# A change to a kernel

A Trainium2 kernel in raw Bass. Each change is traced through the code before it is run; then its result is given, and at the end why.

## The inputs

From the reference program:

~~~python
kernel_name = 'mk_gnn_resnorm_d2_gnn_r8_6b7390'
~~~

The reference program's inputs, by name, type and shape:

~~~text
x: float32 [1250, 512]
src: int32 [21250]
dst: int32 [21250]
edge_weight: float32 [21250]
node_vec1: float32 [1250, 1]
L0_gnn_f_w1: float32 [64, 16]
L0_gnn_f_b1: float32 [16]
L0_gnn_f_w2: float32 [16, 16]
L0_gnn_f_b2: float32 [16]
L0_gnn_s1_w: float32 [4, 16, 512]
L0_gnn_s1_b: float32 [4, 512]
L0_gnn_b1_w: float32 [4, 16, 512]
L0_gnn_b1_b: float32 [4, 512]
L0_gnn_wq: float32 [4, 512, 512]
L0_gnn_bq: float32 [4, 512]
L0_gnn_wk: float32 [4, 512, 512]
L0_gnn_bk: float32 [4, 512]
L0_gnn_wv: float32 [4, 512, 512]
L0_gnn_bv: float32 [4, 512]
L0_gnn_wo: float32 [4, 512, 512]
L0_gnn_bo: float32 [4, 512]
L0_gnn_s2_w: float32 [4, 16, 512]
L0_gnn_s2_b: float32 [4, 512]
L0_gnn_b2_w: float32 [4, 16, 512]
L0_gnn_b2_b: float32 [4, 512]
L0_gnn_m_w1: float32 [4, 512, 512]
L0_gnn_m_b1: float32 [4, 512]
L0_gnn_m_w2: float32 [4, 512, 512]
L0_gnn_m_b2: float32 [4, 512]
L1_gnn_weight: float32 [512, 512]
~~~

## The kernel

This version passes the check below. Parts that the changes do not touch are left out, as marked.

~~~python
from contextlib import ExitStack
import concourse.bass as bass
from concourse import mybir
ALU = mybir.AluOpType
ACT = mybir.ActivationFunctionType
AX = mybir.AxisListType
F32 = mybir.dt.float32
F32R = mybir.dt.float32r
BF16 = mybir.dt.bfloat16
F16 = mybir.dt.float16
I32 = mybir.dt.int32
P = 128
N = 1250
NT = -(-N // P)
NP = NT * P
LAST = N - (NT - 1) * P
D = 512
KT = D // P
H = 4
DH = D // H
LAYERS = 4
C16 = 16
FREQS = 32
EPS = 1e-5
SCALE = float(DH) ** -0.5
ABSENT = -1e30
E = 21250
GK = 3
GE = GK * P
NG = -(-E // GE)
WIN = 32
CHUNK_G = 4
NCH = NG // CHUNK_G
SBUFS = 4
AHEAD = SBUFS - 1
UNROLL_G = 2 * CHUNK_G
# ... lines 37 to 39 left out
GROUPS = NT // 2
PAIR = 2 * P
SLOTS = 6
STACK = SLOTS * C16 + 3
S1, S2, B1, B2, BV, BO, MB2 = range(7)
KINDS, CKINDS = 7, 4
BIAS_ROWS = 3 * LAYERS * KT
BIG = 3.0e38
# ... lines 48 to 53 stand in the diff
PI_IN = 3.1415925
WT_ROUNDS = ((0, 4), (4, 8), (8, NT))
ROUNDS = (
    [(0, d) for d in (0, 1, 2, 3)],
    [(0, d) for d in (4, 5, 6, 7)],
    [(0, 8), (0, 9), (1, 8), (1, 9)],
    [(1, d) for d in (0, 1, 2, 3)],
# ... lines 61 to 71 stand in the diff
    wo_ready=H * NT, x_added=H * NT,
    bn_done=2 * NT, centered=2 * NT, inverted=H * NT, var_eps=2 * NT, h_ready=2 * GROUPS, h_relu=2 * GROUPS, h_split=2 * GROUPS,
    m2_ready=NT, x_mlp=NT,
    piece_hi=4 * H + 2 * KT, piece_split=4 * H + 2 * KT, pads_zero=3,
    bias_cur=1,
)
def build(nc, T, out):
    ctx = ExitStack()
    with ctx:
        def sb(name, shape, dt, c=ctx):
            return c.enter_context(nc.sbuf_tensor(name, shape, dt))
# ... lines 83 to 88 stand in the diff
        cstack = sb("cstack", [STACK, NP], BF16)
        stacks = sb("stacks_sb", [STACK, KINDS, D], BF16)
        bias_all = sb("bias_all", [P, 3, LAYERS, KT], F32)
# ... lines 92 to 105 left out
        fcol_i = sb("fcol_i", [64, 1], I32)
        oT_hi = sb("oT_hi", [P, PAIR], F32R)
        oT_lo = sb("oT_lo", [P, PAIR], F32R)
        with ExitStack() as prep:
            row_raw = sb("row_raw", [KINDS + CKINDS * C16, LAYERS * D], F32, prep)
            row_part = [sb(f"row_part{i}", [KINDS + CKINDS * C16, LAYERS * D], BF16, prep) for i in range(3)]
        with ExitStack() as fin:
# ... lines 113 to 120 stand in the diff
            with ExitStack() as late:
                cpart = [sb(f"cpart{i}", [C16, NP], BF16, late) for i in range(3)]
            sin_a = sb("sin_a", [64, NP], F32, prep)
            sin_b = sb("sin_b", [64, NP], F32, prep)
            hcond = sb("hcond", [33, NP], F32, prep)
# ... lines 126 to 139 stand in the diff
            y2 = sb("y2", [P, 2, D], F32, mlp)
            mw_hi = [sb("mw1_hi", [P, KT, D], F32R, mlp)]
            mw_lo = [sb("mw1_lo", [P, KT, D], F32R, mlp)]
        with ExitStack() as fin:
# ... lines 144 to 189 stand in the diff
            return ps[:, b * 512 + lo:b * 512 + hi]
        S = {name: sem(name) for name in PER}
        piece_in = [sem(f"piece_in{i}") for i in range(2)]
        stacks1_in, stacks2_in = sem("stacks1_in"), sem("stacks2_in")
        noise_in, f_in, bias_in, x_in, edge_in = (sem(n) for n in ("noise_in", "f_in", "bias_in", "x_in", "edge_in"))
        pre_set, rows_in, row_parts, stack_out, stack_zero = (sem(n) for n in ("pre_set", "rows_in", "row_parts", "stack_out", "stack_zero"))
        rchain, dchain, sin_ready, emb_ready, hraw, hexp, hsilu = (sem(n) for n in ("rchain", "dchain", "sin_ready", "emb_ready", "hraw", "hexp", "hsilu"))
        cond_raw, cond_hi, cond_parts, cstack_in, iota_set = (sem(n) for n in ("cond_raw", "cond_hi", "cond_parts", "cstack_in", "iota_set"))
        table_zero, edges_ready, edges_turned, eplan = (sem(n) for n in ("table_zero", "edges_ready", "edges_turned", "eplan"))
        flag_read = sem("flag_read")
        a_dist, a_onehot = sem("a_dist"), sem("a_onehot")
        e_win, e_parts, e_onehot, e_sum, e_added, e_chain = (sem(n) for n in ("e_win", "e_parts", "e_onehot", "e_sum", "e_added", "e_chain"))
# ... lines 202 to 207 stand in the diff
        pool_passed, dve_passed, act_passed = sem("pool_passed"), sem("dve_passed"), sem("act_passed")
        z_ready, z_hi_done, z_split, pad_zero = (sem(n) for n in ("z_ready", "z_hi_done", "z_split", "pad_zero"))
        wt_in = [sem(f"wt_in{i}") for i in range(3)]
        wt_turned, wt_hi_done, wt_split, agg_ready, agg_added, res_ready = (sem(n) for n in ("wt_turned", "wt_hi_done", "wt_split", "agg_ready", "agg_added", "res_ready"))
        stored = [sem(f"stored{i}") for i in range(2)]
# ... lines 213 to 225 stand in the diff
            return slice(c * PAIR, (c + 1) * PAIR)
        NCHUNKS = ((0, 512), (512, 1024), (1024, NP))
        def round_view(PT, n, r):
# ... lines 229 to 232 left out
            j, d = ROUNDS[r][0]
# ... lines 234 to 253 stand in the diff
            sp.dma_start(out[j * P:j * P + n, :], res[0:n, j % 2, :]).then_inc(stored[j % 2], 16)
        block = ctx.enter_context(nc.Block())
        @block.sync
        def _(sp):
            for s in counted:
                sp.sem_inc(s, START)
            sp.wait_ge(pre_set, 1)
            sp.dma_start(sin_a[:, 0:N], T["node_vec1"].rearrange("n o -> o n").broadcast_to([64, N])).then_inc(noise_in, 16)
# ... lines 262 to 290 left out
            for i, part in enumerate(WEIGHT_PART):
                for k in range(CKINDS):
                    sp.dma_start(w_stack[i, :, k].rearrange("j l d -> j (l d)"),
                                 row_part[part][KINDS + k * C16:KINDS + (k + 1) * C16, :]).then_inc(stack_out, 16)
            for part in range(3):
                sp.dma_start(b_stack[part].rearrange("k l d -> k (l d)"), row_part[part][0:KINDS, :]).then_inc(stack_out, 16)
            sp.wait_ge(tables_done, 1)
            sp.dma_start(w_dram.rearrange("t p n -> p t n"), CW[:, 1]).then_inc(w_stored, 16)
# ... lines 299 to 304 stand in the diff
                                 w_stack[:, :, w, bass.ds(l, 1), :].rearrange("i j k o d -> (i j) k (o d)")).then_inc(loaded, 16)
                    sp.dma_start(stacks[SLOTS * C16:STACK, b, :],
# ... lines 307 to 340 stand in the diff
                    sp.wait_ge(wt_turned, 3 * (j - 2))
                sp.dma_start(prob[:, j % 3, 0:N], w_dram[j]).then_inc(wt_in[j % 3], 16)
# ... lines 343 to 349 left out
        def _(pool):
# ... lines 351 to 391 left out
            with pool.Fori(0, LAYERS) as l:
                def wait(name, n):
                    pool.wait_ge(S[name], START + l * PER[name] + n)
# ... lines 395 to 403 left out
                def rest(n):
                    wait("piece_hi", n + 1)
                    raw, hi, lo = piece_parts(n)
                    pool.tensor_tensor(lo, raw, hi.bitcast(F32), ALU.subtract).then_inc(S["piece_split"], 1)
# ... lines 408 to 412 left out
                def h_rest(c, half_):
                    wait("h_relu", 2 * c + half_ + 1)
                    pool.tensor_tensor(hT_lo[:, c % 2, 2 * half_:2 * half_ + 2, :], h32[:, half_],
                                       hT_hi[:, c % 2, 2 * half_:2 * half_ + 2, :].bitcast(F32), ALU.subtract)\
                        .then_inc(S["h_split"], 1)
# ... lines 418 to 427 stand in the diff
                for b in range(3):
                    pool.memset(prob[:, b, N:NP], 0.0).then_inc(S["pads_zero"], 1)
                norm(0)
                norm(1)
                for h in range(H):
# ... lines 433 to 443 left out
                    if h < H - 1:
# ... lines 445 to 451 stand in the diff
                    h_rest(c, 0)
# ... lines 453 to 459 stand in the diff
                rsqrt(3 * NT - 2)
            pool.wait_ge(S["m2_ready"], START + LAYERS * NT)
            pool.memset(prob[:, :, N:NP], 0.0).then_inc(pad_zero, 1)
# ... lines 463 to 469 left out
        def _(act):
# ... lines 471 to 495 left out
            for t in range(NT):
# ... lines 497 to 500 left out
                if t >= 2:
# ... lines 502 to 507 stand in the diff
                def y_hi_(n):
                    t = n % NT
                    wait("y_turned", n + 1)
                    act.activation(yT_hi[:, :, nt(t)], bank(5 + n % 2).rearrange("p (k c) -> p k c", k=KT),
                                   ACT.Copy).then_inc(S["y_hi"], 1)
                def qk_hi_(h, c):
                    wait("qk_ready", GROUPS * h + c + 1)
                    b = qk_bank(h, c)
# ... lines 516 to 530 stand in the diff
                    if r == 0:
                        wait("o_ready", GROUPS * h + g)
                    o, i = round_view(PT_hi, n, r)
                    act.activation(o, i, ACT.Copy).then_inc(S["pt_hi"], 1)
                def o_hi_(h, g):
                    wait("o_ready", GROUPS * h + g + 1)
                    wait("wo_ready", NT * h + 2 * g)
                    act.activation(oT_hi[:], bank(7, 0, PAIR), ACT.Copy).then_inc(S["o_hi"], 1)
                def relu(c, half_):
# ... lines 540 to 545 left out
                    for i in range(2):
                        t = 2 * half_ + i
                        for o in (h32[:, half_, i, :], hT_hi[:, c % 2, t, :]):
# ... lines 549 to 582 stand in the diff
                        i = NT * h + 2 * g + 2
# ... lines 584 to 586 left out
                        for r in range(5):
                            pt_hi_(h, g, r)
                            if last and more:
# ... lines 590 to 609 stand in the diff
                        y_hi_(NT + 2 * c + 2)
                    relu(c, 1)
                    if c < GROUPS - 1:
# ... lines 613 to 619 stand in the diff
            for t in range(NT):
                act.wait_ge(x1_turned, t + 1)
                act.activation(yT_hi[:, :, nt(t)], bank(5 + t % 2).rearrange("p (k c) -> p k c", k=KT), ACT.Copy)\
                   .then_inc(x1_hi, 1)
                if t:
                    act.wait_ge(z_ready, t)
                    act.activation(z_hi[:, t - 1, :], bank(3 + (t - 1) % 2), ACT.Copy).then_inc(z_hi_done, 1)
# ... lines 627 to 637 left out
        def _(dve):
# ... lines 639 to 702 left out
            def window(c, first):
                off = eT[:, 1, :, first].rearrange("p b g -> p g b")
# ... lines 705 to 750 left out
            with dve.Else():
                with dve.Fori(0, NT) as s:
                    with dve.Fori(0, NG) as g:
                        for b in range(GK):
# ... lines 755 to 766 left out
                            for k in range(2):
                                dst = CW[:, k, bass.ds(s, 1), :].rearrange("p o n -> p (o n)")
# ... lines 769 to 771 left out
            def absences(t):
                if t >= 2:
                    dve.wait_ge(mask_done, t - 1)
                dve.tensor_scalar(absent[:, t % 2, :], CW[:, 0, t, :], 0.0, ABSENT, ALU.is_equal, ALU.mult).then_inc(mask_in, 1)
            dve.wait_ge(x_in, 32)
            absences(0)
            for t in range(NT):
                if t + 1 < NT:
                    absences(t + 1)
                if t < NT - 1:
# ... lines 782 to 788 stand in the diff
                    dve.bn_aggr(mv[:, t, :], bn[:, t % 2, :]).then_inc(S["stats_ready"], 1)
            dve.wait_ge(mask_done, NT)
            with dve.Fori(0, LAYERS) as l:
                def wait(name, n):
                    dve.wait_ge(S[name], START + l * PER[name] + n)
# ... lines 794 to 825 left out
                def y_lo_(n):
                    wait("y_hi", n + 1)
                    dve.tensor_tensor(yT_lo[:, :, nt(n % NT)], bank(5 + n % 2).rearrange("p (k c) -> p k c", k=KT),
                                      yT_hi[:, :, nt(n % NT)].bitcast(F32), ALU.subtract).then_inc(S["y_split"], 1)
                def qk_lo_(h, c):
                    wait("qk_hi", GROUPS * h + c + 1)
                    b = qk_bank(h, c)
                    for i, (hi, lo) in enumerate(((q_hi, q_lo), (k_hi, k_lo))):
                        m = dve.scalar_tensor_tensor(out=lo[:, pair(c)], in0=bank(b, i * PAIR, (i + 1) * PAIR),
# ... lines 835 to 852 stand in the diff
                    wait("exped", i + 1)
# ... lines 854 to 862 left out
                    dve.tensor_tensor(lo, i, hi.bitcast(F32), ALU.subtract).then_inc(S["pt_split"], 1)
# ... lines 864 to 872 left out
                def add_mlp(t):
                    wait("m2_ready", t + 1)
                    dve.tensor_tensor(x[:, t, :], bank(4 + 3 * (t % 2)), x[:, t, :], ALU.add).then_inc(S["x_mlp"], 1)
                for t in range(2):
# ... lines 877 to 900 stand in the diff
                        i = NT * h + 2 * g + 2
# ... lines 902 to 904 left out
                        for r in range(5):
                            pt_lo_(h, g, r)
                            if r == 0 and last and not more:
# ... lines 908 to 915 stand in the diff
                                add_wo(h, 2 * g - 2 + r // 2)
# ... lines 917 to 929 left out
                    if h < H - 1:
                        mask(NT * (h + 1))
# ... lines 932 to 938 stand in the diff
                add_wo(H - 1, NT - 2)
# ... lines 940 to 1027 left out
        def _(pe):
            def mm(o, a, b, start, stop):
                return pe.matmul(o, a, b, start=start, stop=stop)
            def mm3(o, a_hi, a_lo, b_hi, b_lo, start, stop):
                mm(o, a_hi, b_hi, start, False)
                mm(o, a_hi, b_lo, False, False)
                return mm(o, a_lo, b_hi, False, stop)
# ... lines 1035 to 1074 left out
            with pe.Else():
                with pe.Fori(0, NT) as s:
                    with pe.Fori(0, NG) as g:
                        for b in range(GK):
                            step = s * NG * GK + g * GK + b
                            pe.wait_ge(g_onehot, step + 1)
                            pe.wait_ge(g_chain, START + 3 * step)
                            for lo, hi in ((0, 512), (512, 1024), (1024, N)):
                                mm(ps[:, lo:hi], oh_src[:], oh_dst[:, 0, lo:hi], True, True)
                                for part in range(3):
                                    m = mm(ps[:, 1536 + lo:1536 + hi], oh_src[:], oh_dst[:, 1 + part, lo:hi],
                                           part == 0, part == 2)
                            m.then_inc(g_sum, 1)
# ... lines 1088 to 1094 stand in the diff
                    wait(*m_last[0])
                    m_last[0] = (name, n)
# ... lines 1097 to 1112 left out
                def turn_y(n):
# ... lines 1114 to 1118 left out
                    if n in (NT, NT + 1):
                        wait("pt_split", PER["pt_split"] - 1 + n - NT)
                    else:
                        wait("y_split", max(n - 1, 0))
                    y = y1[:, n % 3, :] if n < NT else y2[:, n % 2, :]
# ... lines 1124 to 1163 stand in the diff
                        if b in (0, 2, 3):
                            wait("masked", i if b == 2 else max(i - 1, 0))
                        lo, hi = max(b * 512, (i % 2) * N), min((b + 1) * 512, (i % 2 + 1) * N)
                        off = (i % 2) * N
# ... lines 1168 to 1176 left out
                def turn(h, g, r):
# ... lines 1178 to 1180 left out
                    if n < 2:
# ... lines 1182 to 1202 stand in the diff
                    t = 2 * g + j
                    take_m("x_added", NT * h + t + 1)
# ... lines 1205 to 1211 stand in the diff
                    mm3(bank(7), oT_hi[:, cols], oT_lo[:, cols], wo_hi[:], wo_lo[:], h > 0, True).then_inc(S["wo_ready"], 1)
                def hidden(c, half_):
                    n = 2 * c + half_
                    if c:
                        wait("h_relu", n - 1)
# ... lines 1217 to 1223 stand in the diff
                            m = mm3(bank(2 + half_, i * PAIR, (i + 1) * PAIR), mw_hi[0][:, k, nt(t)], mw_lo[0][:, k, nt(t)],
                                    yT_hi[:, k, pair(c)], yT_lo[:, k, pair(c)], k == 0, k == KT - 1)
                    m.then_inc(S["h_ready"], 1)
                def mlp_out(t):
# ... lines 1228 to 1230 left out
                    elif t:
                        wait("x_mlp", t - 1)
# ... lines 1233 to 1239 stand in the diff
                        m = mm3(o, hT_hi[:, c % 2, k, nt(j)], hT_lo[:, c % 2, k, nt(j)], mw_hi[1][:, k, :], mw_lo[1][:, k, :],
                                False, k == KT - 1)
                    m.then_inc(S["m2_ready"], 1)
                pe.wait_ge(stacks1_in, l * 16 * 2 + 16 * 2)
                cond(0)
# ... lines 1245 to 1263 stand in the diff
                        t = 2 * g + 2
                        if g:
                            out_heads(h, g - 1)
                        for r in range(5):
# ... lines 1268 to 1272 left out
                            elif last:
                                if r == 0:
                                    cond(NT)
                                if r == 4:
# ... lines 1277 to 1284 stand in the diff
                    if more:
                        wait("qk_split", GROUPS * (h + 2))
                        scores_a(h + 1, 0, 0)
                        scores_a(h + 1, 0, 1)
# ... lines 1289 to 1295 stand in the diff
                project(H - 1, GROUPS - 1, 0)
# ... lines 1297 to 1367 left out
def kernel(**inputs):
# ... lines 1369 to 1374 left out
    T = {name: nc.dram_tensor(f"in_{name}_dram", a.shape, _mybir.dt.from_np(a.dtype), kind="ExternalInput").ap()
# ... lines 1376 to 1380 left out
~~~

## The check

Each version is built for the chip and then run in the instruction-level simulator with its race detector on. The run must end, and the outputs must be finite and agree with the reference within bounds. A version can fail by a data race, a semaphore race, a deadlock, NaN or inf, wrong values, a read of memory that it has not written, or a refusal by the build. The simulator fills memory that was never written with NaN and refuses most reads of bytes that still belong to an earlier tile. The race detector takes semaphore waits and drains, with what follows from them, as order. Queue order serves between TensorE's matmuls and transposes, except in the row-tile case below; on another engine it does not order a compute instruction's write after an earlier compute instruction's read, whatever the distance. It also counts as data races, when nothing orders them, two engines on one PSUM bank and 32-partition quadrant, reads included; two matmuls from different row tiles of one tiling mode into one bank and quadrant; and two Pool instructions in which different Q7 cores both read or both write the same 16 partitions, the cores being counted from each operand's start partition. A wait on an engine's compute instruction covers its earlier compute instructions. Most reads of SBUF or PSUM bytes last written under another tensor's name are refused, padding included.

## Change 1, to the kernel above

~~~diff
--- before.py
+++ after.py
@@ -48,6 +48,7 @@
 COND_PART = (0, 0, 0, 1, 1, 2)
 WEIGHT_PART = (0, 1, 2, 0, 1, 0)
 START = NT
+CW_TAIL = 2 * NT * N - (4 * NP + 2 * KT * NP + 4 * NP)
 TWO_PI = 6.283185307179586
 TURN = (6.28125, 2029.0 / 2 ** 20, TWO_PI - 6.28125 - 2029.0 / 2 ** 20)
 MAGIC = 1.5 * 2 ** 23
@@ -61,11 +62,17 @@
     [(1, d) for d in (4, 5, 6, 7)],
 )
 assert NT == 10 and NG % UNROLL_G == 0 and UNROLL_G % SBUFS == 0
+LBUFS = 4
+assert H * NT % LBUFS == 0
+QKO = KT
+MLP1 = QKO + 3 * H
+MLP2 = MLP1 + KT
+JOBS = ("v0", "v1", "qk0", "v2", "v3", "qk1", "v4", "v5", "qk2", "v6", "v7", "qk3", "v8", "qk4", "v9")
 PER = dict(
     cond_ready=2 * NT, stats_ready=2 * NT, rstd_ready=2 * NT, y_ready=2 * NT, y_turned=2 * NT,
     y_hi=2 * NT, y_split=2 * NT,
     qk_ready=H * GROUPS, qk_hi=H * GROUPS, qk_split=H * GROUPS,
-    v_ready=H * GROUPS, v_hi=H * GROUPS, v_split=H * GROUPS,
+    v_ready=NT, v_hi=NT, v_split=NT,
     scores_ready=H * NT, masked=H * NT, exped=H * NT, recip_ready=H * NT, probs_ready=H * NT,
     turned=H * GROUPS * 5, pt_hi=H * GROUPS * 5, pt_split=H * GROUPS * 5,
     o_ready=H * GROUPS, o_hi=H * GROUPS, o_split=H * GROUPS,
@@ -83,6 +90,7 @@
         def sem(name):
             return ctx.enter_context(nc.semaphore(name))
         w_dram = nc.dram_tensor("w_table", [NT, P, N], F32).ap()
+        l_dram = nc.dram_tensor("l_table", [NT, P, N], F32).ap()
         w_stack = nc.dram_tensor("w_stack", [SLOTS, C16, CKINDS, LAYERS, D], BF16).ap()
         b_stack = nc.dram_tensor("b_stack", [3, KINDS, LAYERS, D], BF16).ap()
         ident = sb("ident", [P, P], F32)
@@ -113,8 +121,8 @@
             lw_hi = sb("lw_hi", [P, KT, D], F32R, fin)
             lw_lo = sb("lw_lo", [P, KT, D], F32R, fin)
         piece = sb("piece", [P, 2, D], F32)
-        wqkv_hi = sb("wqkv_hi", [P, 3, KT, DH], F32R)
-        wqkv_lo = sb("wqkv_lo", [P, 3, KT, DH], F32R)
+        wqk_hi = sb("wqk_hi", [P, 2, KT, DH], F32R)
+        wqk_lo = sb("wqk_lo", [P, 2, KT, DH], F32R)
         wo_hi = sb("wo_hi", [P, D], F32R)
         wo_lo = sb("wo_lo", [P, D], F32R)
         with ExitStack() as prep:
@@ -126,14 +134,10 @@
             cpart32 = sb("cpart32", [C16, NP], F32, prep)
         x = sb("x", [P, NT, D], F32)
         with ExitStack() as fin:
-            z_hi = sb("z_hi", [P, NT, D], F32R, fin)
-            with ExitStack() as early:
-                x0 = sb("x0", [P, NT, D], F32, early)
-            z_lo = sb("z_lo", [P, NT, D], F32R, fin)
-            lw_raw = sb("lw_raw", [P, KT, D], F32, fin)
+            x0 = sb("x0", [P, NT, D], F32, fin)
         with ExitStack() as tables:
             CW = sb("CW", [P, 2, NT, N], F32, tables)
-        L = sb("L", [P, NT, N], F32)
+        Lr = sb("Lr", [P, LBUFS, NP], F32)
         yT_hi = sb("yT_hi", [P, KT, NP], F32R)
         yT_lo = sb("yT_lo", [P, KT, NP], F32R)
         with ExitStack() as mlp:
@@ -144,46 +148,57 @@
             res = sb("res", [P, 2, D], F32, fin)
         q_hi = sb("q_hi", [P, NP], F32R)
         q_lo = sb("q_lo", [P, NP], F32R)
-        with ExitStack() as edges:
-            eT = sb("eT", [P, 4, GK, NG + UNROLL_G], F32, edges)
-            wres = sb("wres", [P, GK, NG], F32, edges)
-            wpart = sb("wpart", [P, 3, NG, GK], BF16, edges)
-            iota_h = sb("iota_h", [P, NP], F16, edges)
-            grow = sb("grow", [1, 2, NG], F32, edges)
-            grow_i = sb("grow_i", [1, NG + 1], I32, edges)
-            viol = sb("viol", [1, 1], F32, edges)
-            with ExitStack() as load:
-                iota_i = sb("iota_i", [P, NP], I32, load)
-                bias_rows = sb("bias_rows", [BIAS_ROWS, P], F32, load)
-                src_i = sb("src_i", [NG, GE], I32, load)
-                dst_i = sb("dst_i", [NG, GE], I32, load)
-                ef = sb("ef", [NG, 4, GE], F32, load)
-                gcol = sb("gcol", [NG, 2], F32, load)
-            with ExitStack() as full:
-                oh_src = sb("oh_src", [P, P], BF16, full)
-                oh_dst = sb("oh_dst", [P, 4, N], BF16, full)
-            win = sb("win", [P, 2, CHUNK_G * GK, 4, WIN], BF16, edges)
-            onehot = sb("onehot", [P, SBUFS, GK, NP], BF16, edges)
-            dist = sb("dist", [P, 2, NP], F16, edges)
-        with ExitStack() as tables:
-            lnt = sb("lnt", [P, 2, N], F32, tables)
-            absent = sb("absent", [P, 2, N], F32, tables)
         k_hi = sb("k_hi", [P, NP], F32R)
         k_lo = sb("k_lo", [P, NP], F32R)
+        with ExitStack() as prep:
+            behind_tables = sb("behind_tables", [P, CW_TAIL], F32, prep)
+            with ExitStack() as edges:
+                eT = sb("eT", [P, 4, GK, NG + UNROLL_G], F32, edges)
+                wres = sb("wres", [P, GK, NG], F32, edges)
+                wpart = sb("wpart", [P, 3, NG, GK], BF16, edges)
+                iota_h = sb("iota_h", [P, NP], F16, edges)
+                grow = sb("grow", [1, 2, NG], F32, edges)
+                grow_i = sb("grow_i", [1, NG + 1], I32, edges)
+                viol = sb("viol", [1, 1], F32, edges)
+                with ExitStack() as load:
+                    iota_i = sb("iota_i", [P, NP], I32, load)
+                    bias_rows = sb("bias_rows", [BIAS_ROWS, P], F32, load)
+                    src_i = sb("src_i", [NG, GE], I32, load)
+                    dst_i = sb("dst_i", [NG, GE], I32, load)
+                    ef = sb("ef", [NG, 4, GE], F32, load)
+                    gcol = sb("gcol", [NG, 2], F32, load)
+                with ExitStack() as full:
+                    oh_src = sb("oh_src", [P, P], BF16, full)
+                    oh_dst = sb("oh_dst", [P, 4, N], BF16, full)
+                win = sb("win", [P, 2, CHUNK_G * GK, 4, WIN], BF16, edges)
+                onehot = sb("onehot", [P, SBUFS, GK, NP], BF16, edges)
+                dist = sb("dist", [P, 2, NP], F16, edges)
+            with ExitStack() as tables:
+                lnt = sb("lnt", [P, 2, N], F32, tables)
+                absent = sb("absent", [P, 2, N], F32, tables)
         with ExitStack() as mlp:
             hT_hi = sb("hT_hi", [P, 2, KT, PAIR], F32R, mlp)
             hT_lo = sb("hT_lo", [P, 2, KT, PAIR], F32R, mlp)
             h32 = sb("h32", [P, 2, 2, PAIR], F32, mlp)
             mw_hi.append(sb("mw2_hi", [P, KT, D], F32R, mlp))
             mw_lo.append(sb("mw2_lo", [P, KT, D], F32R, mlp))
-            y1 = sb("y1", [P, 3, D], F32, mlp)
-        v_hi = sb("v_hi", [P, NT, DH], F32R)
-        v_lo = sb("v_lo", [P, NT, DH], F32R)
+        with ExitStack() as fin:
+            z_hi = sb("z_hi", [P, NT, D], F32R, fin)
+            z_lo = sb("z_lo", [P, NT, D], F32R, fin)
+        v_hi = sb("v_hi", [P, NT, D], F32R)
+        v_lo = sb("v_lo", [P, NT, D], F32R)
+        with ExitStack() as start_of_layer:
+            wv_hi = sb("wv_hi", [P, KT, D], F32R, start_of_layer)
+            wv_lo = sb("wv_lo", [P, KT, D], F32R, start_of_layer)
+        with ExitStack() as fin:
+            lw_raw = sb("lw_raw", [P, KT, D], F32, fin)
         with ExitStack() as fin:
             WT_hi = sb("WT_hi", [P, 2, NT, P], F32R, fin)
             WT_lo = sb("WT_lo", [P, 2, NT, P], F32R, fin)
         PT_hi = sb("PT_hi", [P, NT, PAIR], F32R)
         PT_lo = sb("PT_lo", [P, NT, PAIR], F32R)
+        with ExitStack() as start_of_layer:
+            y1 = sb("y1", [P, 3, D], F32, start_of_layer)
         prob = sb("prob", [P, 3, NP], F32)
         ps = ctx.enter_context(nc.psum_tensor("ps", [P, 8 * 512], F32))
         def bank(b, lo=0, hi=512):
@@ -202,6 +217,8 @@
         g_chain, g_onehot, g_sum, g_added = (sem(n) for n in ("g_chain", "g_onehot", "g_sum", "g_added"))
         tables_done, w_stored, mask_in, mask_ln, mask_done = (sem(n) for n in ("tables_done", "w_stored", "mask_in", "mask_ln", "mask_done"))
         x0_in = sem("x0_in")
+        l_stored = sem("l_stored")
+        l_in = [sem(f"l_in{i}") for i in range(LBUFS)]
         lw_in, lw_turned, lw_hi_done, lw_split = (sem(n) for n in ("lw_in", "lw_turned", "lw_hi_done", "lw_split"))
         fchain, fstats, frstd, x1_ready, x1_turned, x1_hi, x1_split = (sem(n) for n in ("fchain", "fstats", "frstd", "x1_ready", "x1_turned", "x1_hi", "x1_split"))
         fvar, x0_bn = sem("fvar"), sem("x0_bn")
@@ -213,13 +230,10 @@
         counted = [*S.values(), e_sum, e_chain, g_chain, a_dist, a_onehot]
         def t_bank(n):
             return 5 + n % 2
-        def v_bank(h, c):
-            return 7 if c else t_bank(PER["turned"] // H * h + 1)
+        def job_bank(name):
+            return (7, 2)[JOBS.index(name) % 2]
         def qk_bank(h, c):
-            return 2 + c % 3 if h else (2, 7)[c % 2]
-        def v_slot(h, g, r):
-            c = r + (1 if h else 2)
-            return c if g == 0 and c < GROUPS else None
+            return 2 + c % 3 if h else job_bank(f"qk{c}")
         def nt(t):
             return slice(t * P, (t + 1) * P)
         def pair(c):
@@ -234,20 +248,23 @@
             return PT[:, d:d + 4, j * P:(j + 1) * P], b.rearrange("p (d c) -> p d c", d=4)
         def pieces(h, g, r):
             if h == H - 1 and g == GROUPS - 1:
-                return {0: [4 * H], 1: [4 * H + 1], 3: [4 * H + 2], 4: [4 * H + 3]}.get(r, [])
-            if r == 1 and g == 0 and h:
-                return [4 * h + 3]
-            if r == 1 and 0 < g < 4 and h < H - 1:
-                return [4 * (h + 1) + g - 1]
+                return {0: [MLP1], 1: [MLP1 + 1], 3: [MLP1 + 2], 4: [MLP1 + 3]}.get(r, [])
+            if r == 1 and g == 0:
+                return [QKO + 3 * h + 2]
+            if r == 1 and 0 < g < 3 and h < H - 1:
+                return [QKO + 3 * (h + 1) + g - 1]
             return []
         def piece_parts(n):
             raw = piece[:, n % 2, :]
-            if n >= 4 * H:
-                which, t = divmod(n - 4 * H, KT)
+            if n < QKO:
+                return raw, wv_hi[:, n, :], wv_lo[:, n, :]
+            if n >= MLP1:
+                which, t = divmod(n - MLP1, KT)
                 return raw, mw_hi[which][:, t, :], mw_lo[which][:, t, :]
-            if n % 4 == 3:
+            what = (n - QKO) % 3
+            if what == 2:
                 return raw, wo_hi[:], wo_lo[:]
-            return raw.rearrange("p (t n) -> p t n", t=KT), wqkv_hi[:, n % 4], wqkv_lo[:, n % 4]
+            return raw.rearrange("p (t n) -> p t n", t=KT), wqk_hi[:, what], wqk_lo[:, what]
         def store(sp, j):
             n = P if j < NT - 1 else LAST
             sp.wait_ge(res_ready, j + 1)
@@ -299,6 +316,12 @@
             sp.wait_ge(w_stored, 16)
             sp.wait_ge(stack_zero, 1)
             sp.wait_ge(stack_out, 16 * (SLOTS * CKINDS + 3))
+            for t in range(NT):
+                sp.wait_ge(mask_done, t + 1)
+                sp.dma_start(l_dram[t], CW[:, 0, t, :]).then_inc(l_stored, 16)
+            sp.wait_ge(l_stored, 16 * NT)
+            for i in range(LBUFS):
+                sp.dma_start(Lr[:, i, 0:N], l_dram[i]).then_inc(l_in[i], 16)
             with sp.Fori(0, LAYERS) as l:
                 def load_stacks(w, b, loaded):
                     sp.dma_start(stacks[0:SLOTS * C16, w, :],
@@ -307,34 +330,36 @@
                                  b_stack[:, b, bass.ds(l, 1), :].rearrange("i k o d -> i k (o d)")).then_inc(loaded, 16)
                 def load_piece(n):
                     sp.wait_ge(S["piece_split"], START + l * PER["piece_split"] + max(n - 1, 0))
-                    if n < 4 * H:
-                        h, what = divmod(n, 4)
-                        if what < 3:
-                            w = T[("L0_gnn_wq", "L0_gnn_wk", "L0_gnn_wv")[what]]
+                    dst = piece[:, n % 2, :]
+                    if QKO <= n < MLP1:
+                        h, what = divmod(n - QKO, 3)
+                        if what < 2:
+                            w = T[("L0_gnn_wq", "L0_gnn_wk")[what]]
                             src = w[bass.ds(l, 1), :, h * DH:(h + 1) * DH].rearrange("o (t p) n -> p (o t) n", p=P)
-                            dst = piece[:, n % 2, :].rearrange("p (t n) -> p t n", t=KT)
+                            dst = dst.rearrange("p (t n) -> p t n", t=KT)
                         else:
                             src = T["L0_gnn_wo"][bass.ds(l, 1), h * DH:(h + 1) * DH, :].rearrange("o p n -> p (o n)")
-                            dst = piece[:, n % 2, :]
                     else:
-                        which, t = divmod(n - 4 * H, KT)
-                        src = T[("L0_gnn_m_w1", "L0_gnn_m_w2")[which]][bass.ds(l, 1), t * P:(t + 1) * P, :].rearrange("o p n -> p (o n)")
-                        dst = piece[:, n % 2, :]
+                        name, t = ("L0_gnn_wv", n) if n < QKO else (("L0_gnn_m_w1", n - MLP1) if n < MLP2 else ("L0_gnn_m_w2", n - MLP2))
+                        src = T[name][bass.ds(l, 1), t * P:(t + 1) * P, :].rearrange("o p n -> p (o n)")
                     sp.dma_start(dst, src).then_inc(piece_in[n % 2], 16)
                 sp.wait_ge(S["v_ready"], START + l * PER["v_ready"])
                 load_stacks(slice(S1, CKINDS, 2), slice(S1, BV + 1, 2), stacks1_in)
-                for n in range(4):
+                for n in range(QKO + 2):
                     load_piece(n)
                 sp.wait_ge(S["m2_ready"], START + l * NT)
                 load_stacks(slice(S2, CKINDS, 2), slice(S2, BO + 1, 2), stacks2_in)
                 sp.dma_start(stacks[SLOTS * C16:STACK, MB2:KINDS, :],
                              b_stack[:, MB2:KINDS, bass.ds(l, 1), :].rearrange("i k o d -> i k (o d)")).then_inc(stacks2_in, 16)
-                for n in range(4, PER["piece_split"]):
+                for n in range(QKO + 2, PER["piece_split"]):
                     load_piece(n)
             sp.wait_ge(S["masked"], START + LAYERS * PER["masked"])
-            sp.dma_start(lw_raw[:], T["L1_gnn_weight"].rearrange("(t p) d -> p t d", p=P)).then_inc(lw_in, 16)
+            for i in range(LBUFS):
+                sp.wait_ge(l_in[i], 16 * (LAYERS * H * NT // LBUFS + 1))
             sp.dma_start(x0[:, 0:NT - 1, :], T["x"][0:(NT - 1) * P, :].rearrange("(t p) d -> p t d", p=P)).then_inc(x0_in, 16)
             sp.dma_start(x0[0:LAST, NT - 1, :], T["x"][(NT - 1) * P:N, :]).then_inc(x0_in, 16)
+            sp.wait_ge(S["o_ready"], START + LAYERS * PER["o_ready"])
+            sp.dma_start(lw_raw[:], T["L1_gnn_weight"].rearrange("(t p) d -> p t d", p=P)).then_inc(lw_in, 16)
             sp.wait_ge(pad_zero, 1)
             for j in range(NT):
                 if j >= 3:
@@ -418,10 +443,10 @@
                 wait("h_relu", 0)
                 settled()
                 pool.tensor_copy(bias[:], bias_all[:, :, bass.ds(l, 1), :].rearrange("p k o t -> p k (o t)")).then_inc(S["bias_cur"], 1)
-                for n in range(2):
+                for n in range(QKO):
                     rest(n)
                 rsqrt(NT - 1)
-                for n in range(2, 4):
+                for n in range(QKO, QKO + 2):
                     rest(n)
                 wait("y_turned", NT)
                 settled()
@@ -445,7 +470,7 @@
                         norm(NT * (h + 1))
                         norm(NT * (h + 1) + 1)
                 for n in range(2):
-                    rest(4 * H + KT + n)
+                    rest(MLP2 + n)
                 rsqrt(2 * NT - 2)
                 rsqrt(2 * NT - 1)
                 for c in range(GROUPS):
@@ -453,7 +478,7 @@
                     h_rest(c, 1)
                     if c == 0:
                         for n in range(2, KT):
-                            rest(4 * H + KT + n)
+                            rest(MLP2 + n)
                     if c:
                         for t in (2 * c - 2, 2 * c - 1):
                             rsqrt(2 * NT + t)
@@ -502,6 +527,7 @@
                     act.wait_ge(mask_done, t - 1)
                 act.activation(lnt[:, t % 2, :], CW[:, 0, t, :], ACT.Ln, bias=tiny[:]).then_inc(mask_ln, 1)
             act.wait_ge(w_stored, 16)
+            act.wait_ge(l_stored, 16 * NT)
             with act.Fori(0, LAYERS) as l:
                 def wait(name, n):
                     act.wait_ge(S[name], START + l * PER[name] + n)
@@ -516,15 +542,16 @@
                     act.activation(q_hi[:, pair(c)], bank(b, 0, PAIR), ACT.Identity, bias=bias[:, 0, h:h + 1])
                     act.activation(k_hi[:, pair(c)], bank(b, PAIR, 512), ACT.Identity, bias=bias[:, 1, h:h + 1])\
                        .then_inc(S["qk_hi"], 1)
-                def v_hi_(h, c):
-                    wait("v_ready", GROUPS * h + c + 1)
-                    act.activation(v_hi[:, 2 * c:2 * c + 2, :], bank(v_bank(h, c), 0, PAIR).rearrange("p (t c) -> p t c", t=2),
-                                   ACT.Copy).then_inc(S["v_hi"], 1)
+                def v_hi_(t):
+                    wait("v_ready", t + 1)
+                    act.activation(v_hi[:, t, :], bank(job_bank(f"v{t}")), ACT.Copy).then_inc(S["v_hi"], 1)
                 def exp(i):
                     wait("masked", i + 1)
                     buf = prob[:, i % 3, 0:N]
                     act.activation(buf, buf, ACT.Exp, bias=nmax[:, i % 4:i % 4 + 1], scale=-1.0,
                                    accum_out=rsum[:, i % 4:i % 4 + 1]).then_inc(S["exped"], 1)
+                    wait("masked", i + 1)
+                    act.dma_start(Lr[:, i % LBUFS, 0:N], l_dram[(i + LBUFS) % NT]).then_inc(l_in[i % LBUFS], 16)
                 def pt_hi_(h, g, r):
                     n = (GROUPS * h + g) * 5 + r
                     wait("turned", n + 1)
@@ -549,34 +576,34 @@
                             m = act.activation(o, bank(2 + half_, i * PAIR, (i + 1) * PAIR), ACT.Relu, bias=bias[:, 2, t:t + 1])
                     m.then_inc(S["h_relu"], 1)
                 def piece_hi(n):
-                    if n >= 4 * H:
-                        if n < 4 * H + KT:
-                            wait("masked", H * NT)
-                        else:
-                            wait("o_ready", H * GROUPS)
-                    elif n % 4 < 3:
-                        wait(("qk_ready", "qk_ready", "v_ready")[n % 4], GROUPS * (n // 4))
+                    if n < QKO:
+                        wait("o_ready", 0)
+                    elif n >= MLP2:
+                        wait("o_ready", H * GROUPS)
+                    elif n >= MLP1:
+                        wait("masked", H * NT)
+                    elif (n - QKO) % 3 < 2:
+                        wait("qk_ready", GROUPS * ((n - QKO) // 3))
                     else:
-                        wait("wo_ready", NT * (n // 4))
+                        wait("wo_ready", NT * ((n - QKO) // 3))
                     act.wait_ge(piece_in[n % 2], l * 8 * PER["piece_split"] + 16 * (n // 2 + 1))
                     raw, hi, _ = piece_parts(n)
                     act.activation(hi, raw, ACT.Copy).then_inc(S["piece_hi"], 1)
-                piece_hi(0)
-                piece_hi(1)
+                for n in range(QKO + 2):
+                    piece_hi(n)
                 wait("m2_ready", 0)
                 for t in range(NT):
                     y_hi_(t)
-                    if t in (1, 3):
-                        piece_hi(2 + t // 2)
-                    if t == 3:
+                    if t == 1:
                         wait("bias_cur", 1)
-                    if t % 2 and t >= 3:
-                        qk_hi_(0, (t - 3) // 2)
+                    if t:
+                        v_hi_(t - 1)
+                    if t % 2 == 0 and t:
+                        qk_hi_(0, t // 2 - 1)
                 qk_hi_(0, GROUPS - 1)
-                v_hi_(0, 0)
+                v_hi_(NT - 1)
                 exp(0)
                 exp(1)
-                v_hi_(0, 1)
                 for h in range(H):
                     for g in range(GROUPS):
                         last, more = g == GROUPS - 1, h < H - 1
@@ -590,20 +617,16 @@
                                 qk_hi_(h + 1, r)
                             if r == 2 and not last:
                                 exp(i)
-                            if v_slot(h, g, r):
-                                v_hi_(h, v_slot(h, g, r))
                             for n in pieces(h, g, r):
                                 piece_hi(n)
                     o_hi_(h, GROUPS - 1)
                     if h < H - 1:
                         exp(NT * (h + 1))
                         exp(NT * (h + 1) + 1)
-                        v_hi_(h + 1, 0)
-                wait("v_ready", H * GROUPS)
                 y_hi_(NT)
                 y_hi_(NT + 1)
                 for n in range(2):
-                    piece_hi(4 * H + KT + n)
+                    piece_hi(MLP2 + n)
                 for c in range(GROUPS):
                     relu(c, 0)
                     if c < GROUPS - 1:
@@ -613,7 +636,7 @@
                         y_hi_(NT + 2 * c + 3)
                     if c == 0:
                         for n in range(2, KT):
-                            piece_hi(4 * H + KT + n)
+                            piece_hi(MLP2 + n)
             for t in range(KT):
                 act.wait_ge(lw_turned, t + 1)
                 act.activation(lw_hi[:, t, :], bank(5 + t % 2), ACT.Copy).then_inc(lw_hi_done, 1)
@@ -782,7 +805,7 @@
                     dve.bn_stats(bn[:, t % 2, :], x[:, t, :]).then_inc(S["bn_done"], 1)
                 dve.wait_ge(mask_in, t + 1)
                 dve.wait_ge(mask_ln, t + 1)
-                dve.scalar_tensor_tensor(out=L[:, t, :], in0=lnt[:, t % 2, :], scalar=1.0 / SCALE,
+                dve.scalar_tensor_tensor(out=CW[:, 0, t, :], in0=lnt[:, t % 2, :], scalar=1.0 / SCALE,
                                          in1=absent[:, t % 2, :], op0=ALU.mult, op1=ALU.add).then_inc(mask_done, 1)
                 if t < NT - 1:
                     dve.wait_ge(S["bn_done"], START + t + 1)
@@ -835,18 +858,19 @@
                                                      scalar=bias[:, i, h:h + 1], in1=hi[:, pair(c)].bitcast(F32),
                                                      op0=ALU.add, op1=ALU.subtract)
                     m.then_inc(S["qk_split"], 1)
-                def v_lo_(h, c):
-                    wait("v_hi", GROUPS * h + c + 1)
-                    dve.tensor_tensor(v_lo[:, 2 * c:2 * c + 2, :], bank(v_bank(h, c), 0, PAIR).rearrange("p (t c) -> p t c", t=2),
-                                      v_hi[:, 2 * c:2 * c + 2, :].bitcast(F32), ALU.subtract).then_inc(S["v_split"], 1)
+                def v_lo_(t):
+                    wait("v_hi", t + 1)
+                    dve.tensor_tensor(v_lo[:, t, :], bank(job_bank(f"v{t}")), v_hi[:, t, :].bitcast(F32),
+                                      ALU.subtract).then_inc(S["v_split"], 1)
                 def mask(i):
                     wait("scores_ready", i + 1)
                     if i >= 3:
                         g, j = divmod(i - 3, 2)
                         wait("turned", 5 * g + (5 if j else 3))
+                    dve.wait_ge(l_in[i % LBUFS], l * (16 * H * NT // LBUFS) + 16 * (i // LBUFS + 1))
                     settled()
                     off = (i % 2) * N
-                    dve.tensor_tensor_reduce(prob[:, i % 3, 0:N], ps[:, off:off + N], L[:, i % NT, :], -SCALE, BIG,
+                    dve.tensor_tensor_reduce(prob[:, i % 3, 0:N], ps[:, off:off + N], Lr[:, i % LBUFS, 0:N], -SCALE, BIG,
                                              ALU.add, ALU.min, nmax[:, i % 4:i % 4 + 1]).then_inc(S["masked"], 1)
                 def recip(i):
                     r = slice(i % 4, i % 4 + 1)
@@ -877,24 +901,25 @@
                     center(t)
                     norm(t)
                 for t in range(NT):
+                    if t >= 2:
+                        v_lo_(t - 2)
+                    if t == 3:
+                        wait("bias_cur", 1)
+                    if t % 2 and t >= 3:
+                        qk_lo_(0, (t - 3) // 2)
                     if t + 2 < NT:
                         center(t + 2)
-                    if t == 4:
-                        wait("bias_cur", 1)
-                    if t % 2 == 0 and t >= 4:
-                        qk_lo_(0, (t - 4) // 2)
                     y_lo_(t)
                     if t + 2 < NT:
                         norm(t + 2)
                     if t == 3:
                         stats(NT - 1)
-                qk_lo_(0, GROUPS - 2)
+                v_lo_(NT - 2)
                 qk_lo_(0, GROUPS - 1)
-                v_lo_(0, 0)
+                v_lo_(NT - 1)
                 mask(0)
                 mask(1)
                 recip(0)
-                v_lo_(0, 1)
                 for h in range(H):
                     for g in range(GROUPS):
                         last, more = g == GROUPS - 1, h < H - 1
@@ -908,8 +933,6 @@
                                 center(NT)
                             if last and more:
                                 qk_lo_(h + 1, r)
-                            if v_slot(h, g, r):
-                                v_lo_(h, v_slot(h, g, r))
                             if r == 1 and last and not more:
                                 norm(NT)
                             if g and r in (0, 2):
@@ -932,7 +955,6 @@
                         add_wo(h, NT - 2)
                         recip(NT * (h + 1))
                         mask(NT * (h + 1) + 1)
-                        v_lo_(h + 1, 0)
                         add_wo(h, NT - 1)
                 y_lo_(NT)
                 y_lo_(NT + 1)
@@ -1088,7 +1110,7 @@
             pe.wait_ge(cstack_in, 16 * SLOTS)
             pe.wait_ge(tables_done, 1)
             with pe.Fori(0, LAYERS) as l:
-                m_last = [("x_mlp", 0)]
+                m_last = [("v_split", NT)]
                 def wait(name, n):
                     pe.wait_ge(S[name], START + l * PER[name] + n)
                 def take_m(name, n):
@@ -1124,40 +1146,41 @@
                     for k in range(KT):
                         m = pe.transpose(bank(5 + n % 2, k * P, (k + 1) * P), y[:, k * P:(k + 1) * P], ident[:])
                     m.then_inc(S["y_turned"], 1)
+                def job_bank_free(name):
+                    j = JOBS.index(name)
+                    if j < 2:
+                        wait(("x_mlp", "h_relu")[j], 0)
+                        return
+                    was = JOBS[j - 2]
+                    if was[0] == "v":
+                        wait("v_split", int(was[1]) + 1)
+                    else:
+                        wait("qk_split", int(was[2]) + 1)
                 def qk(h, c):
                     if h == 0:
                         wait("y_split", 2 * c + 2)
-                        wait("qk_split", max(c - 1, 0))
-                        if c < 2:
-                            wait(("h_relu", "x_mlp")[c], 0)
+                        job_bank_free(f"qk{c}")
                     elif c < 3:
                         wait("masked", NT * h)
                     else:
                         wait("qk_split", GROUPS * h + c - 2)
                     if c == 0:
-                        wait("piece_split", 4 * h + 2)
+                        wait("piece_split", QKO + 3 * h + 2)
                     for i in range(2):
                         o = bank(qk_bank(h, c), i * PAIR, (i + 1) * PAIR)
                         for k in range(KT):
-                            m = mm3(o, wqkv_hi[:, i, k, :], wqkv_lo[:, i, k, :], yT_hi[:, k, pair(c)], yT_lo[:, k, pair(c)],
+                            m = mm3(o, wqk_hi[:, i, k, :], wqk_lo[:, i, k, :], yT_hi[:, k, pair(c)], yT_lo[:, k, pair(c)],
                                     k == 0, k == KT - 1)
                     m.then_inc(S["qk_ready"], 1)
-                def values(h, c):
-                    if c:
-                        take_m("v_split", GROUPS * h + c + 1)
-                    elif h == 0:
-                        wait("y_split", NT)
-                    else:
-                        wait("pt_split", PER["pt_split"] // H * h)
-                    if c == 0:
-                        wait("piece_split", 4 * h + 3)
-                    for j in range(2):
-                        t = 2 * c + j
-                        o = bank(v_bank(h, c), j * P, (j + 1) * P)
-                        mm(o, cstack[:, nt(t)], stacks[:, BV, h * DH:(h + 1) * DH], True, False)
-                        for k in range(KT):
-                            m = mm3(o, yT_hi[:, k, nt(t)], yT_lo[:, k, nt(t)], wqkv_hi[:, 2, k, :], wqkv_lo[:, 2, k, :],
-                                    False, k == KT - 1)
+                def values(t):
+                    wait("y_split", t + 1)
+                    job_bank_free(f"v{t}")
+                    if t == 0:
+                        wait("piece_split", QKO)
+                    o = bank(job_bank(f"v{t}"))
+                    mm(o, cstack[:, nt(t)], stacks[:, BV, :], True, False)
+                    for k in range(KT):
+                        m = mm3(o, yT_hi[:, k, nt(t)], yT_lo[:, k, nt(t)], wv_hi[:, k, :], wv_lo[:, k, :], False, k == KT - 1)
                     m.then_inc(S["v_ready"], 1)
                 def scores(i, chunks):
                     for b in chunks:
@@ -1182,21 +1205,17 @@
                         wait("y_split", NT - 1 + n)
                     else:
                         wait("pt_split", n - 1)
-                    if g == 0 and r == 1:
-                        wait("v_split", GROUPS * h + 1)
                     for at, (j, d) in enumerate(ROUNDS[r]):
                         m = pe.transpose(bank(5 + n % 2, at * P, (at + 1) * P), prob[:, (NT * h + 2 * g + j) % 3, d * P:(d + 1) * P],
                                          ident[:])
                     m.then_inc(S["turned"], 1)
                 def out_heads(h, g):
                     take_m("o_split", GROUPS * h + g + 1)
-                    if g == 0:
-                        wait("v_split", GROUPS * (h + 1))
                     order = (8, 9, 0, 1, 2, 3, 4, 5, 6, 7)
                     for d in order:
                         if d in (8, 0, 4):
                             wait("pt_split", (GROUPS * h + g) * 5 + {8: 3, 0: 4, 4: 5}[d])
-                        m = mm3(bank(7, 0, PAIR), v_hi[:, d, :], v_lo[:, d, :], PT_hi[:, d, :], PT_lo[:, d, :],
+                        m = mm3(bank(7, 0, PAIR), v_hi[:, d, h * DH:(h + 1) * DH], v_lo[:, d, h * DH:(h + 1) * DH], PT_hi[:, d, :], PT_lo[:, d, :],
                                 d == order[0], d == order[-1])
                     m.then_inc(S["o_ready"], 1)
                 def project(h, g, j):
@@ -1205,7 +1224,7 @@
                     if j == 0:
                         wait("o_split", GROUPS * h + g + 1)
                     if g == 0 and j == 0:
-                        wait("piece_split", 4 * h + 4)
+                        wait("piece_split", QKO + 3 * h + 3)
                     cols = slice(j * P, (j + 1) * P)
                     if h == 0:
                         mm(bank(7), cstack[:, nt(t)], stacks[:, BO, :], True, False)
@@ -1217,7 +1236,7 @@
                     if half_ == 0:
                         wait("y_split", NT + 2 * c + 2)
                     if n == 0:
-                        wait("piece_split", 4 * H + KT)
+                        wait("piece_split", MLP2)
                     for i in range(2):
                         t = 2 * half_ + i
                         for k in range(KT):
@@ -1233,7 +1252,7 @@
                     if j == 0:
                         wait("h_split", 2 * c + 2)
                     if t == 0:
-                        wait("piece_split", 4 * H + 2 * KT)
+                        wait("piece_split", MLP2 + KT)
                     o = bank(4 + 3 * j)
                     mm(o, cstack[:, nt(t)], stacks[:, MB2, :], True, False)
                     for k in range(KT):
@@ -1245,19 +1264,18 @@
                 cond(1)
                 for t in range(NT):
                     turn_y(t)
-                    if t == 2:
-                        qk(0, 0)
-                    if t % 2 and t >= 5:
-                        qk(0, (t - 3) // 2)
+                    if t:
+                        values(t - 1)
+                    if t % 2 == 0 and t:
+                        qk(0, t // 2 - 1)
                 qk(0, GROUPS - 1)
-                values(0, 0)
+                values(NT - 1)
                 pe.wait_ge(stacks2_in, l * 16 * 3 + 16 * 3)
                 wait("qk_split", GROUPS)
                 wait("pads_zero", 3)
                 for t in range(2):
                     scores_a(0, t, 0)
                     scores_a(0, t, 1)
-                values(0, 1)
                 for h in range(H):
                     for g in range(GROUPS):
                         last, more = g == GROUPS - 1, h < H - 1
@@ -1277,8 +1295,6 @@
                                     cond(NT + 1)
                             elif r < 4:
                                 scores_a(h, t + r // 2, r % 2)
-                            if v_slot(h, g, r):
-                                values(h, v_slot(h, g, r))
                             if g and r == 0:
                                 project(h, g - 1, 0)
                     out_heads(h, GROUPS - 1)
@@ -1289,7 +1305,6 @@
                         project(h, GROUPS - 1, 0)
                         scores_a(h + 1, 1, 0)
                         scores_a(h + 1, 1, 1)
-                        values(h + 1, 0)
                         project(h, GROUPS - 1, 1)
                 turn_y(NT)
                 turn_y(NT + 1)
~~~

### Trace

1. Diff hunks in order.
 - Constants: CW_TAIL, LBUFS=4, and new piece numbering QKO=4, MLP1=16, MLP2=20. JOBS is added, and the v semaphores count NT.
 - DRAM l_table is added.
 - SBUF: wqk replaces wqkv, x0 lies over Lr, and L becomes the ring Lr. Edge buffers sit behind behind_tables. y1 goes over prob, v becomes [P,NT,D], wv and lw_raw go over PT, and z goes over v.
 - Semaphores l_stored and l_in are added.
 - job_bank, pieces and piece_parts are rewritten.
 - SP: stores of CW[:,0], Lr loads, six first pieces, and later x0 and lw_raw loads.
 - Pool: `rest` order is rest 0..3, `rsqrt(NT-1)`, then rest 4,5.
 - ACT: v_hi_ per tile, Lr reload after each exp, six piece_hi at the layer start.
 - DVE: v_lo_ per tile, qk_lo_ moved earlier, mask reads Lr.
 - PE: values per tile, with bank waits by JOBS.

2. Layout. CW takes 2·10·1250 = 25000 floats. Lr+yT+q+k take 5120+10240+5120 = 20480, so behind_tables is 4520 floats and the edge buffers begin exactly where CW ends. x0 (5120 floats) lies exactly on Lr. y2+mw1 (20480 B) lies exactly on q and k. hT, h32 and mw2 take 36864 B of v's 40960.

3. In-place table: does DVE overwrite CW[:,0,t] while ACT's Ln still reads it? `dve.wait_ge(mask_ln, t + 1)` precedes the write, and absent comes from DVE itself behind `mask_in`. SP stores after `mask_done`, and ACT and SP both wait `l_stored, 16 * NT` before reuse. No race there.

4. Ring Lr. i=0 reloads row 4 into slot 0 for i=4. i=36 reloads row 40%10=0 for i=0 of the next layer, and i=39 reloads row 3 into slot 3. The DVE wait for i=39 is l·160+160, and for the next layer's i=0 it is (l+1)·160+16. Each reload waits for `masked, i+1`, so one DMA per l_in is in flight. SP's end value is 16·41 = 656 = 16+4·160. The counts agree.

5. PSUM jobs. PE order is v0, v1, qk0, v2, v3, qk1, v4, v5, qk2, v6, v7, qk3, v8, qk4, v9, matching JOBS. Even places use bank 7 and odd places bank 2; each waits for the split of the job two before. v0 and v1 wait for last layer's x_mlp and h_relu. `m_last` = ("v_split", NT) guards bank 7 before out_heads. The removed v_split waits in turn concerned banks 5/6, which v no longer uses.

6. y1 over prob: the pad memset of prob buffer 0 touches floats 1250..1279, inside y1 slot 2. Pool has `wait("y_turned", NT)` first, so y1 is already consumed.

7. Pieces: the order is 0..5 at the start, then 6 (wo of head 0), 7, 8, 9 and on to 15 in the last head, then 16..19, then 20..23. Each number is visited once and in order. wv over PT: `wait("o_ready", 0)` covers the previous layer's PT reads.

8. Start of layer 0 across engines. Question: can piece 5 be split before anybody needs it? PE's `qk(0, 0)` at t=2 runs `wait("piece_split", QKO + 3 * h + 2)`, that is START+6, so it needs Pool's rest(4) and rest(5). Earlier, two pieces were enough.

9. Pool's order is `for n in range(QKO): rest(n)`, then `rsqrt(NT - 1)`, then `for n in range(QKO, QKO + 2): rest(n)`. So rest(4) and rest(5) stand behind rsqrt(9). The body of rsqrt is left out. Its index meaning can be checked: the layer's end has `rsqrt(2 * NT + t)` for t up to 7 and then `rsqrt(3 * NT - 2)` for tile 8, leaving tile 9 to `rsqrt(NT - 1)` in the next layer. It needs tile 9's variance.

10. Who supplies that variance? Before the layer loop, `bn_aggr(mv[:, t, :] ...)` stands under `if t < NT - 1`, covering tiles 0..8. Tile 9 comes from `if t == 3: stats(NT - 1)` inside DVE's y loop, at the end of trip 3.

11. DVE trips in the new order:
 - t=0: center(2), y_lo(0), norm(2).
 - t=1: center(3), y_lo(1), norm(3).
 - t=2: v_lo(0), center(4), y_lo(2), norm(4).
 - t=3: v_lo(1), `wait("bias_cur", 1)`, `qk_lo_(0, 0)`, center(5), y_lo(3), norm(5), stats(9).

 So qk_lo_(0,0) now precedes stats(9). In the old text the first qk_lo_ came at t=4, after `stats(NT - 1)`.

12. Following the waits:
 - DVE qk_lo_(0,0) waits `qk_hi` START+1.
 - ACT's qk_hi_(0,0) at t=2 waits `qk_ready` START+1.
 - PE's qk(0,0) waits `piece_split` START+6.
 - Pool's rest(4), rest(5) wait behind rsqrt(9).
 - rsqrt(9) waits for stats(9).
 - stats(9) stands on DVE behind qk_lo_(0,0).

 A closed cycle. Could PE get past with fewer splits? The count at that point is START+4 in layer 0, since only rest(0..3) ran; no other printed instruction increments piece_split. Could v_lo(1) stop DVE earlier? values needs `piece_split` QKO=4 and y_split 2, both met, and the bank waits of step 5 are met in layer 0 too, so DVE does reach qk_lo_.

13. If rsqrt held no wait for tile 9's statistics, it would use unready data; a form of rsqrt without that dependence cannot have passed before. Whether it waits on stats_ready directly or through var_eps from another step, the source is stats(9). In-order queues let no engine skip its wait: the PSUM page of the Trainium skill calls the VectorE and GpSimd queues strict FIFO.

14. Remaining places, briefly. lw_raw lies over WT_hi: ACT waits all four lw_turned before its later work, and lw_raw loads after the last o_ready. z over v follows PE's last MLP work. The ACT, DVE and PE rotation of v and qk is otherwise consistent: qk1 needs v_split 3, which DVE gives at the start of t=4.

15. Weighing: layout, ring counts and bank waits hold. The cycle of step 12 does not depend on timing and is met in layer 0, long before outputs exist. The expected end is a deadlock: Pool at rsqrt(9), DVE at qk_lo_(0,0), PE at qk(0,0). What remains uncertain is only the unprinted body of rsqrt.

Verdict before the run: it deadlocks (chance of passing: 4 in 100).

### Result

The version failed with a data race.

~~~text
RaceCondition: Single-core race (core 0)
WRITE(cpart0) without proper synchronization with prior op WRITE(row_part2) which is Activation instruction #5, but this WRITE is only synchronized with Activation instructions through #4.
Prior Instruction I-1138 : ACT Activation wait:S[rchain]>=3 out=[dt.bfloat16@row_part2_set:[[2048, 71], [1, 2048]]] in=[dt.float32@row_raw_set:[[2048, 71], [1, 2048]], 0, 1, 0] func=ActivationFunctionType.Copy  update:S[row_parts]++1
Current Instruction I-1140 : ACT Activation wait:S[cond_raw]>=1 out=[dt.bfloat16@cpart0_set:[[1280, 16], [1, 1280]]] in=[dt.float32@ps_set+1536:[[4096, 16], [1, 1280]], 0, 1, 0] func=ActivationFunctionType.Copy  update:S[cond_hi]++1
~~~

## Trying a fix

ACT #5 writes `row_part2`; ACT #6 then writes `cpart0` with only #4 covered, so the names share bytes. Counting from `row_raw`: 8192 + 3·4096 = 20480 bytes. `piece`, `wqkv_hi`, `wqkv_lo` and `wo_hi`, `wo_lo` formerly took 4096 + 2·6144 + 4096 = 20480, so `cpart0` and `sin_a` began behind the row buffers. The lines `wqk_hi`, `wqk_lo` take 2·4096, leaving 16384: both now begin on `row_part2`. A wait alone would not save `row_part2`, which SP copies only after `cond_parts`, so it gets separate bytes. Padding costs 4096 permanently; behind `dist` lies space unused during preparation. Separately, steps 8 to 12 hold, likely, as `rsqrt` is unprinted: `rest(4)` and `rest(5)` stand behind `rsqrt(NT - 1)`, while `qk_lo_(0, 0)` precedes `stats(NT - 1)`. Pool has to split both pieces first.

~~~diff
--- before.py
+++ after.py
@@ -117,5 +117,5 @@
         with ExitStack() as prep:
             row_raw = sb("row_raw", [KINDS + CKINDS * C16, LAYERS * D], F32, prep)
-            row_part = [sb(f"row_part{i}", [KINDS + CKINDS * C16, LAYERS * D], BF16, prep) for i in range(3)]
+            row_part = [sb(f"row_part{i}", [KINDS + CKINDS * C16, LAYERS * D], BF16, prep) for i in range(2)]
         with ExitStack() as fin:
             lw_hi = sb("lw_hi", [P, KT, D], F32R, fin)
@@ -174,4 +174,5 @@
                 onehot = sb("onehot", [P, SBUFS, GK, NP], BF16, edges)
                 dist = sb("dist", [P, 2, NP], F16, edges)
+                row_part.append(sb("row_part2", [KINDS + CKINDS * C16, LAYERS * D], BF16, edges))
             with ExitStack() as tables:
                 lnt = sb("lnt", [P, 2, N], F32, tables)
@@ -444,9 +445,7 @@
                 settled()
                 pool.tensor_copy(bias[:], bias_all[:, :, bass.ds(l, 1), :].rearrange("p k o t -> p k (o t)")).then_inc(S["bias_cur"], 1)
-                for n in range(QKO):
+                for n in range(QKO + 2):
                     rest(n)
                 rsqrt(NT - 1)
-                for n in range(QKO, QKO + 2):
-                    rest(n)
                 wait("y_turned", NT)
                 settled()
~~~

The lower row buffers now end at 16384, where `cpart0` and `sin_a` begin. From `CW`, the edge buffers end near 149976 bytes; with 4096 more they stay below the 158720 where `prob` ends. `y1` ends at 149504, and `prob` is written after `stack_out` has been waited for. Pieces 4 and 5 depend only on SP and ACT, so the cycle opens. The risk is an unprinted use of `prob` or another overlay hidden by the early stop. Chance of passing: 66 in 100.

The patched version passed the check.

The run confirms that the layout with `row_part2` behind `dist` passes; it was not run on a chip. The first fault is cured without added order, for 4096 more edge bytes. Hunk 3 rests on the unprinted `rsqrt` and was not tested alone; moving `stats(NT - 1)` earlier is another place. "depend only on SP and ACT" is false: `load_piece` waits for `piece_split`, which Pool raises. The message gives the second write as I-1140, not "#6".

## Why change 1 failed

The allocator reuses bytes once a `with` closes, and that reuse adds no order between the old and new tensors; equal sums of 20480 bytes had kept them apart.

A chip could be harmed. SP copies `row_part2` to `b_stack` only after waiting for `cond_parts`, which DVE raises after the `cpart0` write, so the copy would read `cpart0`'s bytes in place of `row_part2`'s. The strict FIFO that the PSUM page states for ScalarE holds nothing back for a DMA. No run printed here shows corrupted values.

The trace in hindsight. Step 2 went wrong by omission: it added up `CW`, `Lr` and the layer buffers but never the block before `x`, although step 1 recorded "wqk replaces wqkv". Step 15 then declared that "layout, ring counts and bank waits hold". The unchecked assumption was that shrinking weights is harmless.

The cycle of steps 8 to 13 is likely a genuine second fault, but the failing run stopped earlier, in preparation, so it was never observed. The patched version puts all six `rest` calls before `rsqrt(NT - 1)` and so lacks that cycle; its pass does not show that the old order would have deadlocked. Step 15's expected end, a deadlock, did not come about, and its statement that only the unprinted body of `rsqrt` remained uncertain is false: the block before `x` had not been checked.

To carry over. When a change resizes or moves a buffer in a scoped, address-reusing layout, add up the bytes before each later tensor, find which tensors now share bytes with it, and check that the last use of one is ordered before the first write of the other.
